# A change to a kernel

A Trainium2 kernel in raw Bass. Each change is traced through the code before it is run; then its result is given, and at the end why.

## The inputs

The reference program's inputs, by name, type and shape:

~~~text
x: float32 [32, 128, 128]
ctx_1024: float32 [32, 120, 128]
fside_BxSxS2_0: float32 [32, 128, 120]
mask_BxSxS2_ik1: int32 [32, 128, 120]
mask_1x1xSxS2_bk1: bool [1, 1, 128, 120]
g_xattn: float32 [2]
g_ffn: float32 [2]
L0_xattn_wq_k: float32 [128, 128]
L0_xattn_wq_b: float32 [128]
L0_xattn_wk_k: float32 [128, 128]
L0_xattn_wk_b: float32 [128]
L0_xattn_wv_k: float32 [128, 128]
L0_xattn_wv_b: float32 [128]
L0_xattn_wo_k: float32 [128, 128]
L0_xattn_wo_b: float32 [128]
L0_ffn_Wg: float32 [128, 8]
L0_ffn_W1: float32 [8, 128, 512]
L0_ffn_b1: float32 [8, 512]
L0_ffn_W2: float32 [8, 512, 128]
L0_ffn_b2: float32 [8, 128]
L1_xattn_w_q: float32 [128, 128]
L1_xattn_b_q: float32 [128]
L1_xattn_w_k: float32 [128, 128]
L1_xattn_b_k: float32 [128]
L1_xattn_w_v: float32 [128, 128]
L1_xattn_b_v: float32 [128]
L1_xattn_w_o: float32 [128, 128]
L1_xattn_b_o: float32 [128]
L1_ffn_Wg: float32 [8, 128]
L1_ffn_W1: float32 [8, 512, 128]
L1_ffn_b1: float32 [8, 512]
L1_ffn_Wo: float32 [128, 256]
L1_ffn_bo: float32 [128]
~~~

## The kernel

This version passes the check below. Parts that the changes do not touch are left out, as marked.

~~~python
from contextlib import ExitStack
import concourse.bass as bass
from concourse import mybir
B, S, S2, D = 32, 128, 120, 128
H = 16
DH = D // H
E = 8
HID0 = 512
HID1 = 256
TOPK = 2
TOKENS = B * S
CAP = -(-TOKENS * TOPK * 105 // (E * 100))
SLOTS = E * CAP
CB = 4
NCH = B // CB
CT = CB * S
CK = CB * S2
RING = 3
RING_Y = 8
PAIRS = H // 2
HALF = 64
SLOT_ROWS = 6 * DH
SHIFT_ROW = SLOT_ROWS
# ... lines 24 to 26 left out
SCALE = 1.0 / float(DH) ** 0.5
# ... lines 28 to 41 left out
RING_O = 8
# ... lines 43 to 50 left out
PAIRS_E = E // 2
R_UP, R_SG, R_GA, R_ACC = 3, 3, 4, 3
UNITS = B * PAIRS_E
class Waits:
    def __init__(self, eng):
        self.eng, self.stood = eng, {}
    def wait_ge(self, sem, value):
        if value > self.stood.get(sem.name, 0):
            self.stood[sem.name] = value
# ... lines 60 to 78 stand in the diff
SLOTS_ALL = after_slot(NCH - 1) + 29
def step_count(n, k):
    return n * ROUTE_STEPS + k if n < NCH else NCH * ROUTE_STEPS + (n - NCH) * WEIGH_STEPS + k
def flamingo(nc, t, out, scratch):
    top = ExitStack()
    def sem(name):
        return top.enter_context(nc.semaphore(name))
    def sems(name, n):
        return [sem(f"{name}{k}_") for k in range(n)]
# ... lines 88 to 124 left out
    vx = sb(top, "v_spread", [S2, 2, 4 * 128])
# ... lines 126 to 198 left out
    atts = (att0, att1)
    q_dram, k_dram, s_dram, den_dram, inv_dram = (scratch[n] for n in ("q", "k", "shift", "den", "inv"))
# ... lines 201 to 204 left out
    ld_first, ld_w, ld_rows = sem("ld_first"), sem("ld_w"), sems("ld_rows", 2)
    const, kop_zero, spread0, spread1 = sem("const"), sem("kop_zero"), sem("spread0"), sem("spread1")
    spare_in, ones_in = sem("spare_rows"), sems("ones_row", RING)
    cols_done, tanh_done, bo_done, run0 = sem("cols"), sem("tanh"), sem("bo"), sem("r_run0")
    ln_stats, ln_aggr, ln_pow, ln_rstd = sems("ln_stats", 2), sems("ln_aggr", 2), sems("ln_pow", 2), sems("ln_rstd", 2)
    ln_norm, ln_T, ln_Tout = sems("ln_norm", 2), sems("ln_T", 2), sems("ln_Tout", 2)
    mm_q, q_proj, q_part, q_left, q_out, q_in = sem("mm_q"), sem("q_proj"), sem("q_part"), sem("q_left"), sem("q_out"), sems("q_in", RING)
    mm_k, k_proj, k_part, k_left, k_out, k_in = sem("mm_k"), sem("k_proj"), sem("k_part"), sem("k_left"), sem("k_out"), sems("k_in", RING)
    x_bias, mm_v, v_done = sem("x_bias"), sem("mm_v"), sem("v_rows")
    mask_in, neg_done, group_in = sem("mask"), sem("neg"), sems("group", 2)
    score, row_max, shift_0, shift_part = sem("score"), sem("row_max"), sem("shift_0"), sem("shift_part")
# ... lines 216 to 222 stand in the diff
    gather, combine, ld_bo1, vbo_done = sems("gather", RING_Y), sem("combine"), sem("ld_bo1"), sem("f_bo")
    c_exp, f_xT, xT_out, xT_in, ld_last, f_less, ld_b1 = sem("c_exp"), sem("f_xT"), sem("xT_out"), sems("xT_in", 2), sems("ld_last", 2), sem("f_less"), sem("ld_b1")
    ld_f1, not_last_done, f_wh, f_wl, f_xh, f_xl = sem("ld_f1"), sem("not_last"), sem("f_wh"), sem("f_wl"), sem("f_xh"), sem("f_xl")
    f_up, f_sig, f_gated, f_sum, f_total = sem("f_up"), sem("f_sig"), sem("f_gated"), sem("f_sum"), sem("f_total")
    f_turn, f_gT, f_out, f_x, out_sem = sem("f_turn"), sem("f_gT"), sem("f_out"), sem("f_x"), sem("out")
# ... lines 228 to 244 left out
    def order_by_half(a):
        return a.rearrange("p (t i) -> p i t", i=2)
    def shift_parts_of(l, U, j):
        by_part = atts[l].sparts[:, U % 2].rearrange("p s h -> p (s h)").rearrange("p (i s t) -> p i s t", i=2, s=3)
        return by_part[:, :, j, :]
# ... lines 250 to 261 left out
    def tensor_program(pe):
        on = Waits(pe)
# ... lines 264 to 280 left out
        def project_q(C):
            bank = misc(("q", C), q_proj, C + 1)
            on.wait_ge(ln_Tout[0], C + 1)
            pe.matmul(bank[:, 0:CT], wq[:, C // NCH, :], xnT[:, 0, :], start=True, stop=True).then_inc(mm_q, 1)
# ... lines 285 to 314 left out
        def turn_shift(l, i):
            U = l * B + i
            bank = misc(("s", U), shift_To, U + 1)[0:3 * H, 0:S // 2].bitcast(BF16)
            on.wait_ge(shift_part, 2 * U + 2)
            pe.transpose(bank, atts[l].sparts[:, U % 2].rearrange("p s h -> p (s h)"), ident_b).then_inc(shift_T, 1)
# ... lines 320 to 332 left out
        def weighted_sums(l, i):
# ... lines 334 to 336 left out
            on.wait_ge(v_spread, (l + 1) * U - l * B + 1 + l)
            on.wait_ge(spread1, 4)
            on.wait_ge(o_raw, U)
            if l == 0:
                on.wait_ge(gate_v, 2 * U + 2)
                on.wait_ge(gate_p, 2 * U + 2)
                for g in range(4):
                    for j in range(4):
                        h, rows = 4 * j + g, slice(32 * j, 32 * j + 32)
                        pe.matmul(sums[rows], vx[:, k2, h * 32:(h + 1) * 32], atts[0].expG[:, k2, h, :], start=(g == 0), stop=(g == 3), skip_group_check=True)
                for g in range(4):
                    for j in range(4):
                        h, rows = 4 * j + g, slice(32 * j, 32 * j + 32)
                        ins = pe.matmul(others[rows], onesx[:, g, :], expT[:, k2, h, :], start=False, stop=(g == 3), skip_group_check=True)
# ... lines 351 to 360 stand in the diff
            C = l * NCH + c
            bank = misc(("o", C), x_new, C + 1)
            on.wait_ge(o_T, C + 1)
            for b in range(CB):
                for k in range(l + 1):
                    ins = pe.matmul(bank[:, b * D:(b + 1) * D], atts[l].oT[:, k, (CB * c + b) % RING_O, :], wo[:, l + k, :], start=(k == 0), stop=(k == l))
            ins.then_inc(mm_o, 1)
        def gate_logits(n):
            bank = misc(("gate", n), rt, step_count(n, 1))
# ... lines 370 to 373 left out
        def ranks(n):
# ... lines 375 to 382 left out
        def behind(l, s):
            for P in range(1, NCH + 2):
                o, at = s - start_slot(P), prep_at(P)
# ... lines 386 to 464 left out
        def ups1(w):
            i, c, b, p = of_unit(w)
            rows = slice(b * S, (b + 1) * S)
# ... lines 468 to 494 left out
        def expert1(w):
            i_turn, i_down = row_behind(w, 1, 3), row_behind(w, 2, 1)
            if i_turn is not None:
                turn1(i_turn)
            if i_down is not None:
                down1(i_down)
            if w < UNITS:
                ups1(w)
# ... lines 503 to 512 left out
    def scalar_program(act):
        on = Waits(act)
        def normalise_rows(who, n, c):
# ... lines 516 to 524 left out
            for b in range(CB):
                act.activation(xn[:, slot, b, :], x[:, c * CB + b, :], ACT.Identity, bias=r_s[:, 3, b:b + 1], scale=r_s[:, 2, b:b + 1]).then_inc(ln_norm[who], 1)
        def take_turned(who, n):
            on.wait_ge(ln_T[who], n + 1)
            if who == 0:
                on.wait_ge(mm_q, n)
            else:
                on.wait_ge(mm_gate, n)
            if who and n >= NCH:
                on.wait_ge(not_last_done, 1)
                on.wait_ge(xT_out, 16 * (n - NCH))
                act.activation(xTs[:, :], ps[:, bank_of[("T", who, n)], :], ACT.Identity, bias=ident[:, D - 1:D], scale=not_last[:, 0:1]).then_inc(f_xT, 1)
            act.copy(xnT[:, who, :], ps[:, bank_of[("T", who, n)], :]).then_inc(ln_Tout[who], 1)
        def take_projected(k, C):
            l = C // NCH
            f, p, dram_out, part, left = split_of(k, C)
            on.wait_ge(mm_k if k else mm_q, C + 1)
            on.wait_ge(cols_done, 2)
            on.wait_ge(left, 2 * C)
            act.activation(f, ps[:, bank_of[("k" if k else "q", C)], 0:CK if k else CT], ACT.Identity, bias=cols[:, 2 * l + k:2 * l + k + 1],
                           scale=1.0 if k else SCALE).then_inc(k_proj if k else q_proj, 1)
        def part0(k, C):
            f, p, dram_out, part, left = split_of(k, C)
            on.wait_ge(k_proj if k else q_proj, C + 1)
            on.wait_ge(dram_out, 48 * C)
            act.copy(p[:, 0, :], f).then_inc(part, 1)
        def part1(k, C):
            f, p, dram_out, part, left = split_of(k, C)
            on.wait_ge(left, 2 * C + 1)
            act.copy(p[:, 1, :], f).then_inc(part, 1)
        def make_gates():
# ... lines 556 to 568 stand in the diff
            on.wait_ge(shift_out[U % 2], 16 * (U // 2))
            act.copy(atts[l].spT[:, U % 2, :], ps[0:3 * H, bank_of[("s", U)], 0:S // 2].bitcast(BF16)).then_inc(shift_To, 1)
            on.wait_ge(shift_To, U + 1)
            if l:
                on.wait_ge(shift_in[U % 4], 32 * (U // 4))
            act.dma_start(s_dram[i], atts[l].spT[:, U % 2, :]).then_inc(shift_out[U % 2], 16)
        def exps(l, i, r):
            U = l * B + i
# ... lines 577 to 579 left out
            act.activation(atts[l].expT[:, k2, 4 * r:4 * r + 4, :], ps[0:S2, T_BANKS[G % 3], :].rearrange("p (h q) -> p h q", h=4), ACT.Exp).then_inc(exp_done, 1)
        def spread_v(l, i):
            U, (c, b) = l * B + i, divmod(i, CB)
            dst, v = vx[:, i % 2, :], v_rows[:, c % 2, b, :]
            rows = list(dst.ap[0])
            on.wait_ge(v_done, l * NCH + c + 1)
            on.wait_ge(spread0, 2)
            on.wait_ge(av, U - 1)
            if l == 0:
# ... lines 589 to 608 stand in the diff
                        part1(1, C)
# ... lines 610 to 619 stand in the diff
                        part1(0, C)
            for j in range(NCH):
# ... lines 622 to 629 stand in the diff
                if l == 1 and o == POST["exp"]:
                    on.wait_ge(rt, step_count(n, 8))
                    act.activation(cw[:, 1], cw[:, 0], ACT.Exp).then_inc(c_exp, 1)
                    act.activation(csum[:, 1, :], csum[:, 0, :], ACT.Exp).then_inc(c_exp, 1)
        def attention(l):
            if l == 0:
                take_projected(1, 0)
# ... lines 637 to 639 left out
            take_turned(0, l * NCH)
            if l == 0:
                make_gates()
            take_projected(0, l * NCH)
            part0(0, l * NCH)
# ... lines 645 to 656 stand in the diff
                    take_sums(l, i - LAG_AV)
                behind(l, s)
        def e_high(n):
# ... lines 660 to 662 left out
            act.copy(xeh[:, n % 2, 0:w], ps[:, TURN_BANKS[n % 2], 0:w]).then_inc(e_T_high, 1)
        def e_gelus(n):
# ... lines 665 to 667 left out
            for q in range(NC0):
                on.wait_ge(e_up, NC0 * n + q + 1)
                act.activation(hT[:, n % 2, q, 0:w], ps[:, H_BANKS[q], 0:w], ACT.Gelu_apprx_tanh, bias=b1[:, e_, q:q + 1]).then_inc(e_gelu, 1)
# ... lines 671 to 676 left out
        def high_weights(e_):
# ... lines 678 to 680 left out
            act.copy(vh[:, e_, :], vw[:, e_, :]).then_inc(f_wh, 1)
        def high_rows(c):
            on.wait_ge(xT_in[c % 2], 16 * (c // 2 + 1))
            on.wait_ge(f_up, 2 * PAIRS_E * CB * (c - 1))
            act.copy(xh[:, c % 2, :], xT1[:, c % 2, :]).then_inc(f_xh, 1)
        def expert1(w):
            i, c, b, p = of_unit(w)
            if w == 0:
                high_rows(0)
                high_weights(0)
                high_weights(1)
            if w < PAIRS_E - 1:
                high_weights(2 * w + 2)
                high_weights(2 * w + 3)
            if b == 1 and p == 0 and c + 1 < NCH:
                high_rows(c + 1)
            if w < UNITS:
                on.wait_ge(f_up, 2 * w + 2)
                on.wait_ge(f_gated, 2 * (w - R_SG) + 2)
                up = ps[:, 2 * (w % R_UP):2 * (w % R_UP) + 2, HID1:2 * HID1]
                act.activation(sg[:, w % R_SG, :].rearrange("p (k n) -> p k n", k=2), up, ACT.Sigmoid).then_inc(f_sig, 1)
            i_turn = row_behind(w, 1, 3)
            if i_turn is not None:
                on.wait_ge(f_turn, i_turn + 1)
                on.wait_ge(f_out, i_turn - 1)
# ... lines 706 to 715 stand in the diff
            expert1(w)
    def vector_program(dve):
        on = Waits(dve)
        def stat_rows(who, n, l, c):
# ... lines 720 to 722 left out
            else:
                on.wait_ge(x_new, l * NCH + c + 1)
# ... lines 725 to 731 left out
        def rstd(who, n):
# ... lines 733 to 739 left out
            dve.scalar_tensor_tensor(r, t_, 1.5, y, ALU.add, ALU.mult).then_inc(ln_rstd[who], 1)
            on.wait_ge(ln_rstd[who], 4 * n + 3)
            dve.scalar_tensor_tensor(m_r, m_v[:, :, 0], -1.0, r, ALU.mult, ALU.mult).then_inc(ln_rstd[who], 1)
        def take_v(C):
            l = C // NCH
            on.wait_ge(mm_v, C + 1)
            on.wait_ge(v_spread, CB * (C - 1) if C <= NCH else B + 2 * CB * (C - 1 - NCH))
            dve.tensor_tensor(v_rows[:, C % 2], ps[0:S2, bank_of[("v", C)], :].rearrange("p (b d) -> p b d", b=CB),
                              bv[0:S2, l:l + 1, :].broadcast_to([S2, CB, D]), ALU.add).then_inc(v_done, 1)
        def maxima(l, i, r):
            U = l * B + i
            G = 4 * U + r
            on.wait_ge(score, G + 1)
            on.wait_ge(shift_part, 2 * U - 2)
            dve.tensor_reduce(atts[l].shift[:, U % 2, 4 * r:4 * r + 4], ps[:, S_BANKS[G % 2], 0:4 * S2].rearrange("p (h k) -> p h k", h=4),
                              AX_X, ALU.max, negate=True).then_inc(row_max, 1)
        def gate(l, i, p):
# ... lines 757 to 763 left out
        def invert(l, c):
            C, a = l * NCH + c, atts[l]
            on.wait_ge(den_in[C % 2], 16 * (C // 2 + 1))
            on.wait_ge(inv_out, 16 * (C - 1))
            dve.reciprocal(a.inv[:, c % 2, :], a.den[:, c % 2, :]).then_inc(inverse, 1)
        def scale(l, c):
            C, a = l * NCH + c, atts[l]
            lo = (CB * c) % RING_O
            on.wait_ge(o_raw, l * B + CB * (c + 1))
            if l == 0:
                on.wait_ge(inv_in[c % 2], 16 * (c // 2 + 1))
# ... lines 775 to 781 stand in the diff
            C = l * NCH + c
            xs = x[:, c * CB:(c + 1) * CB, :]
            on.wait_ge(mm_o, C + 1)
            on.wait_ge(x_bias, CB * (C + 1))
            dve.scalar_tensor_tensor(xs, ps[:, bank_of[("o", C)], :].rearrange("p (b d) -> p b d", b=CB), tg_x[:, l:l + 1], xs, ALU.mult, ALU.add).then_inc(x_new, 1)
        def take_logits(n):
            on.wait_ge(mm_gate, n + 1)
            on.wait_ge(rt, step_count(n, 0))
            dve.tensor_copy(lg[:], ps[:, bank_of[("gate", n)], 0:CB * E].rearrange("p (b e) -> p b e", b=CB)).then_inc(rt, 1)
# ... lines 791 to 799 left out
        def one_hot(n):
# ... lines 801 to 807 left out
        def choose_sum(n):
            dve.tensor_tensor(gate_e[:, 0, :], mx8[:, :, 1], mx8[:, :, 0], ALU.subtract).then_inc(rt, 1)
            on.wait_ge(rt, step_count(n, 6))
            dve.tensor_tensor(oh_b[:], oh[:, 0], oh[:, 1], ALU.add).then_inc(rt, 1)
        def take_ranks(n):
            on.wait_ge(mm_rank, n + 1)
            for j in range(TOPK):
                dve.tensor_tensor(prod[:, j], oh[:, j], ps[:, bank_of[("rank", n)], 0:CB * E].rearrange("p (b e) -> p b e", b=CB), ALU.mult).then_inc(rt, 1)
        def positions(n):
            on.wait_ge(rt, step_count(n, 10))
            dve.tensor_reduce(pos[:], prod[:], AX_X, ALU.add).then_inc(rt, 1)
            dve.tensor_reduce(tot_f[:], oh_b[:].rearrange("p b e -> p e b"), AX_X, ALU.add).then_inc(rt, 1)
            on.wait_ge(r_exp, n + 1)
            dve.tensor_scalar(gate_e[:, 2, :], gate_e[:, 1, :], 1.0, None, ALU.add).then_inc(rt, 1)
            on.wait_ge(rt, step_count(n, 11))
            dve.tensor_scalar(keep[:], pos[:], float(CAP), None, ALU.is_lt).then_inc(rt, 1)
            dve.scalar_tensor_tensor(dest[:], ixf[:], float(CAP), pos[:], ALU.mult, ALU.add).then_inc(rt, 1)
            on.wait_ge(rt, step_count(n, 12))
            dve.tensor_tensor(run_f[:], run_f[:], tot_f[:], ALU.add).then_inc(rt, 1)
            on.wait_ge(rt, step_count(n, 13))
            dve.reciprocal(gate_e[:, 0, :], gate_e[:, 2, :]).then_inc(rt, 1)
        def slots(n):
# ... lines 830 to 832 left out
            dve.tensor_scalar(tmp[:], keep[:], -SKIP, SKIP, ALU.mult, ALU.add).then_inc(rt, 1)
# ... lines 834 to 838 left out
            dve.tensor_tensor(slot_put[:, :, sl], dest[:], tmp[:], ALU.add).then_inc(rt, 1)
# ... lines 840 to 849 left out
        def combination(c):
# ... lines 851 to 854 left out
            dve.tensor_reduce(csum[:, 2, :], cw[:, 1], AX_X, ALU.add).then_inc(rt, 1)
            on.wait_ge(rt, step_count(n, 9))
            dve.scalar_tensor_tensor(csum[:, 2, :], csum[:, 2, :], EPS_GATE, csum[:, 1, :], ALU.mult, ALU.add).then_inc(rt, 1)
            on.wait_ge(rt, step_count(n, 10))
            dve.tensor_scalar(csum[:, 2, :], csum[:, 2, :], 1.0, None, ALU.add).then_inc(rt, 1)
# ... lines 860 to 863 left out
            dve.tensor_tensor(cw[:, 3], cw[:, 2], oh[:, 0], ALU.add).then_inc(rt, 1)
            on.wait_ge(rt, step_count(n, 14))
            dve.tensor_tensor(comb[:, c], cw[:, 3], inverse, ALU.mult).then_inc(rt, 1)
        def add_bo(c):
            n = NCH + c
            on.wait_ge(rt, step_count(n, 15))
            dve.tensor_reduce(csum[:, 0, :], comb[:, c], AX_X, ALU.add).then_inc(rt, 1)
# ... lines 871 to 873 left out
            for b in range(CB):
                ins = dve.scalar_tensor_tensor(x[:, c * CB + b, :], vbo[:], csum[:, 0, b:b + 1], x[:, c * CB + b, :], ALU.mult, ALU.add)
            ins.then_inc(rt, 1)
        def add_y(i):
            on.wait_ge(gather[i % RING_Y], 32 * (i // RING_Y + 1))
            dve.scalar_tensor_tensor(x[:, i, :], got[:, i % RING_Y, 0, :], slot_w[:, 0, i:i + 1], x[:, i, :], ALU.mult, ALU.add).then_inc(combine, 1)
# ... lines 880 to 888 stand in the diff
                    invert(l, c)
                if s - out_slot(c) == OUT["scale"]:
                    scale(l, c)
            for P in range(1, NCH):
                o, C, at = s - start_slot(P), l * NCH + P, prep_at(P)
                if l == 1 and P == 2 and -5 <= o < -1:
                    add_y(CB * P + o + 5)
                if l == 1 and P > 2 and o in (-8, -6, -4, -2):
                    add_y(CB * P + (o + 8) // 2)
                if o == at["stat"]:
                    stat_rows(0, C, l, P)
                if o == at["rstd"]:
                    rstd(0, C)
            for j in range(NCH):
                o, n = s - after_slot(j), l * NCH + j
                if o == POST["stat"]:
# ... lines 905 to 912 stand in the diff
                    one_hot(n)
                    if l == 0:
                        choose_sum(n)
# ... lines 916 to 923 stand in the diff
                        slots(n)
                else:
                    if o == POST["weigh"]:
                        combination(j)
                    if o == POST["add_bo"]:
                        add_bo(j)
        def attention(l):
            for s in range(SLOTS_MAIN):
                i, r = divmod(s, 4)
                early(l, s)
                if i < B:
                    maxima(l, i, r)
                if l == 0 and r == 2 and 0 <= i - LAG_T < B:
# ... lines 937 to 944 stand in the diff
            on.wait_ge(e_up, NC0 * NG * (e_ - 1))
            dve.tensor_copy(w1h[:, e_ % 2], w1[:, e_]).then_inc(e_w, 1)
# ... lines 947 to 952 left out
        def e_take(n):
# ... lines 954 to 958 left out
            ins = dve.tensor_tensor(yb[:, n % 3, 0:full_, :], y3[:, 0:full_, :], b2[:, e_:e_ + 1, :].broadcast_to([128, full_, D]), ALU.add)
# ... lines 960 to 980 left out
        def take_out(i):
            on.wait_ge(f_out, i + 1)
            on.wait_ge(rt, step_count(NCH + i // CB, WEIGH_STEPS))
            dve.scalar_tensor_tensor(x[:, i, :], ps[:, bank_of[("down", i)], 0:D], tg_f[:, 1:2], x[:, i, :], ALU.mult, ALU.add).then_inc(f_x, 1)
        def expert1(w):
            i, c, b, p = of_unit(w)
            if w == 0:
                low_rows(0)
                low_weights(0)
                low_weights(1)
            if w < PAIRS_E - 1:
                low_weights(2 * w + 2)
                low_weights(2 * w + 3)
            if b == 1 and p == 0 and c + 1 < NCH:
                low_rows(c + 1)
            if w < UNITS:
                on.wait_ge(f_sig, w + 1)
                on.wait_ge(rt, step_count(NCH + c, 15))
                if p == 0:
                    dst = acc[:, i % R_ACC, :]
                    on.wait_ge(f_total, i - R_ACC + 1)
                else:
                    m = (PAIRS_E - 1) * i + p - 1
                    dst = ga[:, m % R_GA, :]
                    on.wait_ge(f_sum, m - R_GA + 1)
                for k in range(2):
                    half = slice(k * HID1, (k + 1) * HID1)
                    dve.scalar_tensor_tensor(dst[:, half], ps[:, 2 * (w % R_UP) + k, 0:HID1], comb[:, c, b, 2 * p + k:2 * p + k + 1],
                                             sg[:, w % R_SG, half], ALU.mult, ALU.mult).then_inc(f_gated, 1)
            i_down = row_behind(w, 2, 1)
            if i_down is not None:
                take_out(i_down)
# ... lines 1013 to 1045 left out
    def gpsimd_program(pool):
        on = Waits(pool)
# ... lines 1048 to 1057 left out
        def left0(k, C):
            f, p, dram_out, part, left = split_of(k, C)
            on.wait_ge(part, 2 * C + 1)
            pool.tensor_tensor(f, f, p[:, 0, :], ALU.subtract).then_inc(left, 1)
        def left1(k, C):
            f, p, dram_out, part, left = split_of(k, C)
# ... lines 1064 to 1081 left out
        def rest_of_shift(l, i):
            U, a = l * B + i, atts[l]
            on.wait_ge(shift_0, 2 * U + 1)
            pool.tensor_tensor(order_by_half(a.rest[:, U % 2]), order_by_half(a.shift[:, U % 2]), shift_parts_of(l, U, 0), ALU.subtract).then_inc(shift_part, 1)
            on.wait_ge(shift_0, 2 * U + 2)
            pool.tensor_tensor(shift_parts_of(l, U, 2), order_by_half(a.rest[:, U % 2]), shift_parts_of(l, U, 1), ALU.subtract).then_inc(shift_part, 1)
        def gate(l, i, p):
# ... lines 1089 to 1095 left out
        def send(c, m):
# ... lines 1097 to 1107 left out
        def behind(l, s):
            for P in range(1, NCH + 2):
                o, C, at = s - start_slot(P), l * NCH + P, prep_at(P)
# ... lines 1111 to 1117 left out
                if P < NCH:
# ... lines 1119 to 1124 left out
                    if o == at["bias"]:
# ... lines 1126 to 1132 left out
            for j in range(NCH):
                o = s - after_slot(j)
                if o == POST["power"]:
                    powers(1, l * NCH + j)
                if l == 0 and 0 <= o - POST["send"] < CB * TOPK:
                    send(j, o - POST["send"])
# ... lines 1139 to 1146 stand in the diff
                    gate(l, i - LAG_T, 1)
                behind(l, s)
        def less_last(e_):
# ... lines 1150 to 1152 left out
        def expert1(w):
            i, c, b, p = of_unit(w)
            if w >= UNITS:
                return
            if p > 0:
                m = (PAIRS_E - 1) * i + p - 1
                on.wait_ge(f_gated, 2 * w + 2)
                on.wait_ge(f_sum, m)
                pool.tensor_tensor(acc[:, i % R_ACC, :], acc[:, i % R_ACC, :], ga[:, m % R_GA, :], ALU.add).then_inc(f_sum, 1)
            if p == PAIRS_E - 1:
                on.wait_ge(f_sum, (PAIRS_E - 1) * (i + 1))
                on.wait_ge(f_turn, i - 1)
                pool.tensor_tensor(total[:, i % 2, :], acc[:, i % R_ACC, 0:HID1], acc[:, i % R_ACC, HID1:2 * HID1], ALU.add).then_inc(f_total, 1)
# ... lines 1166 to 1178 stand in the diff
        pool.memset(vx[:], 0.0).then_inc(spread0, 1)
        pool.memset(onesx[:], 0.0).then_inc(spread0, 1)
        on.wait_ge(spread0, 2)
# ... lines 1182 to 1191 left out
        for s in range(SLOTS_MAIN, SLOTS_ALL):
# ... lines 1193 to 1214 left out
    def sync_program(sp):
        on = Waits(sp)
# ... lines 1217 to 1227 left out
        def part_out(k, C, slot, part, count, same):
# ... lines 1229 to 1231 left out
            src = p[:, part:part + 1, :].broadcast_to([D, count, width]) if same else p[:, part:part + count, :]
            if C >= NCH:
                on.wait_ge((k_in if k else q_in)[(C - NCH) % RING], (32 if k else 64) * ((C - NCH) // RING + 1))
            sp.dma_start((k_dram if k else q_dram)[c][:, slot:slot + count, :], src).then_inc(dram_out, 16)
        def parts_out(k, C, p):
# ... lines 1237 to 1241 left out
            slot, part, count, same = (((0, 0, 3, True), (3, 1, 2, True), (5, 2, 1, True)) if k else
# ... lines 1243 to 1246 left out
        def fetch_q(C):
# ... lines 1248 to 1250 left out
            for i in range(2):
                rows = slice(HALF * i + SHIFT_ROW, HALF * i + SHIFT_ROW + 3)
                sp.dma_start(qop[rows, r, :, :], t["zeros"][0:3]).then_inc(q_in[r], 16)
            on.wait_ge(q_out, 48 * (C + 1))
            for i in range(2):
                sp.dma_start(qop[HALF * i:HALF * i + SLOT_ROWS, r, :, :],
                             q_dram[c].rearrange("(t i d) s n -> i (d s) t n", i=2, d=DH)[i]).then_inc(q_in[r], 16)
        def fetch_k(C):
            r, c = C % RING, C % NCH
            ring_free(C)
            on.wait_ge(k_out, 48 * (C + 1))
            on.wait_ge(ones_in[r], 32)
            for i in range(2):
                sp.dma_start(kop[HALF * i:HALF * i + SLOT_ROWS, r, :, i, :],
                             k_dram[c].rearrange("(t i d) s n -> i (d s) t n", i=2, d=DH)[i]).then_inc(k_in[r], 16)
# ... lines 1266 to 1274 left out
        def put_shift(l, i):
# ... lines 1276 to 1278 left out
            for par in range(2):
                src = s_dram[i][par * 3 * PAIRS:(par + 1) * 3 * PAIRS, :].rearrange("(s t) q -> s t q", s=3)
                sp.dma_start(qop[HALF * par + SHIFT_ROW:HALF * par + SHIFT_ROW + 3, (l * NCH + c) % RING, :, b * S:(b + 1) * S], src).then_inc(shift_in[U % 4], 16)
        def zero_slots(k):
            flat = scratch["xe"].rearrange("n d -> (n d)")
            at = k * 128 * 1024
            w = min(1024, (SLOTS * D - at) // 128)
            sp.dma_start(flat[at:at + w * 128].rearrange("(p n) -> p n", p=128), t["zero_rows"][:, 0:w]).then_inc(zeroed, 16)
# ... lines 1287 to 1292 left out
        def send_den(l, c):
            C, o, lo = l * NCH + c, atts[l].oT, (CB * c) % RING_O
            on.wait_ge(o_raw, l * B + CB * (c + 1))
            for j in range(4):
# ... lines 1297 to 1305 stand in the diff
            on.wait_ge(inverse, C - 1)
            sp.dma_start(atts[l].den[:, c % 2, :], den_dram[c].rearrange("h b q -> (h b q)").rearrange("(p n) -> p n", p=128)).then_inc(den_in[C % 2], 16)
        def send_inverse(l, c):
            C = l * NCH + c
            on.wait_ge(inverse, C + 1)
            sp.dma_start(inv_dram[c].rearrange("h b q -> (h b q)").rearrange("(p n) -> p n", p=128), atts[l].inv[:, c % 2, :]).then_inc(inv_out, 16)
        def fetch_inverse(l, c):
            C, src, rden = l * NCH + c, inv_dram[c], atts[l].rden
            on.wait_ge(inv_out, 16 * (C + 1))
            on.wait_ge(o_T, C - 1 - l)
            if l == 0:
# ... lines 1317 to 1326 stand in the diff
        def fetch_xT(c):
            on.wait_ge(xT_out, 16 * (c + 1))
            on.wait_ge(f_xh, c - 1)
            on.wait_ge(f_xl, c - 1)
            sp.dma_start(xT1[:, c % 2, :], scratch["xT"][c]).then_inc(xT_in[c % 2], 16)
        def behind(l, s):
            for c in range(NCH):
                o = s - out_slot(c)
                if o == OUT["den_out"]:
                    send_den(l, c)
                if o == OUT["den_in"]:
                    fetch_den(l, c)
                if o == OUT["rden_out"]:
# ... lines 1340 to 1351 left out
            for P in range(1, NCH + 2):
                o, C, at = s - start_slot(P), l * NCH + P, prep_at(P)
                with_k, with_q = l == 0 or 1 < P < NCH, P < NCH
                if with_k and o in at["k_out"]:
                    parts_out(1, C, at["k_out"].index(o))
                if with_q and o in at["q_out"]:
                    parts_out(0, C, at["q_out"].index(o))
                if with_q and o == at["q_fetch"]:
                    fetch_q(C)
                if with_k and o == at["k_fetch"]:
# ... lines 1362 to 1365 left out
                if s % 16 == 12:
                    load_group(s // 16 + 1)
            if l == 1 and s % 8 == 0 and 0 < s // 8 <= E:
                bias_row(s // 8 - 1)
                if s // 8 + 1 < E:
                    last_row(s // 8 + 1)
# ... lines 1372 to 1378 stand in the diff
            e_, a, w = JOBS[n]
            full_, part_ = group_rows(n)
# ... lines 1381 to 1395 left out
        def experts0():
            on.wait_ge(x_new, NCH)
            sp.dma_start(b1[:], t["b1"]).then_inc(ld_w2, 16)
            sp.dma_start(b2[:], t["b2"].partition_broadcast(128)).then_inc(ld_w2, 16)
            for k, (lo, hi) in enumerate(((0, 1), (1, E))):
                sp.dma_start(w1[:, lo:hi], t["w1"][:, lo:hi]).then_inc(ld_e[k], 16)
                sp.dma_start(w2[:, lo:hi], t["w2"][:, lo:hi]).then_inc(ld_e[k], 16)
            e_fetch(0)
            e_fetch(1)
            for n in range(NJ):
                if n + 2 < NJ:
                    e_fetch(n + 2)
                if n >= 1:
                    e_store(n - 1)
            e_store(NJ - 1)
        def store(i, n):
            on.wait_ge(f_x, i + n)
            sp.dma_start(out[:, i:i + n, :], x[:, i:i + n, :]).then_inc(out_sem, 16)
        for dst, src in ((x[:, 0:CB, :], t["x"][:, 0:CB, :]), (ctxT[:, 0:CK], t["ctxT"][:, 0:CK]), (wk[:], t["wk"]),
                         (cols[:], t["cols"]), (ident[:], t["ident"]), (wq[:], t["wq"])):
            sp.dma_start(dst, src).then_inc(ld_first, 16)
        for dst, src in ((g_in, t["g"].partition_broadcast(S)), (bo, t["bo"].partition_broadcast(S)), (wv, t["wv"]),
                         (bv, t["bv"].partition_broadcast(S)), (cbf, t["cbf"]), (wo, t["wo"]), (iota8, t["iota8"]), (wg, t["wg"])):
            sp.dma_start(dst[:], src).then_inc(ld_w, 16)
# ... lines 1420 to 1437 left out
        for dst, src in ((vw, "f1_w1"), (vo, "f1_wo")):
            sp.dma_start(dst[:], t[src]).then_inc(ld_f1, 16)
# ... lines 1440 to 1445 left out
            parts_out(0, NCH, p)
        fetch_q(NCH)
        attention(1)
        for s in range(SLOTS_MAIN, SLOTS_ALL):
            behind(1, s)
        for c in range(NCH - 1):
            if c + 2 < NCH:
                fetch_xT(c + 2)
            store(c * CB, CB)
        for i in range(B - CB, B):
            store(i, 1)
        on.wait_ge(out_sem, 16 * (NCH - 1 + CB))
    with nc.Block() as block:
        block.tensor(tensor_program)
# ... lines 1460 to 1465 left out
def kernel(**inputs):
# ... lines 1467 to 1472 left out
    import ml_dtypes
    bf = ml_dtypes.bfloat16
# ... lines 1475 to 1482 stand in the diff
        "ctxT": c(a["ctx_1024"].reshape(B * S2, D).T),
        "groupT": c(a["fside_BxSxS2_0"].transpose(2, 0, 1)),
# ... lines 1485 to 1487 left out
        "mask1T": c(a["mask_1x1xSxS2_bk1"][0, 0].T),
        "wq": c(np.stack([a["L0_xattn_wq_k"], a["L1_xattn_w_q"].T], 1)),
        "wk": c(np.stack([a["L0_xattn_wk_k"], a["L1_xattn_w_k"].T], 1)),
        "wv": c(np.stack([a["L0_xattn_wv_k"], a["L1_xattn_w_v"].T], 1)),
        "wo": c(np.stack([a["L0_xattn_wo_k"], wo1[0], wo1[1]], 1)),
# ... lines 1493 to 1515 left out
    scratch = {
        "q": nc.dram_tensor("scratch_q", (NCH, D, 6, CT), BF16, kind="Internal").ap(),
        "k": nc.dram_tensor("scratch_k", (NCH, D, 6, CK), BF16, kind="Internal").ap(),
        "shift": nc.dram_tensor("scratch_shift", (B, 3 * H, S), BF16, kind="Internal").ap(),
        "xe": nc.dram_tensor("scratch_xe", (SLOTS, D), F32, kind="Internal").ap(),
        "den": nc.dram_tensor("scratch_den", (NCH, H, CB, S), F32, kind="Internal").ap(),
        "inv": nc.dram_tensor("scratch_inv", (NCH, H, CB, S), F32, kind="Internal").ap(),
# ... lines 1523 to 1528 left out
~~~

## The check

Each version is built for the chip and then run in the instruction-level simulator with its race detector on. The run must end, and the outputs must be finite and agree with the reference within bounds. A version can fail by a data race, a semaphore race, a deadlock, NaN or inf, wrong values, a read of memory that it has not written, or a refusal by the build. The simulator fills memory that was never written with NaN and refuses most reads of bytes that still belong to an earlier tile.

## Change 1, to the kernel above

~~~diff
--- before.py
+++ after.py
@@ -60,19 +60,19 @@
             self.eng.wait_ge(sem, value)
 def start_slot(P):
     return {1: 0, 2: 5}.get(P, 16 * (P - 2))
-NEAR = dict(k_project=0, k_take=0, k_part0=1, k_left0=1, k_part1=2, k_left1=2, k_out=(1, 2, 3), k_fetch=12,
-            stat=0, power=1, rstd=2, norm=3, turn=4, turned=4, bias=8,
-            q_project=5, q_take=5, q_part0=6, q_left0=6, q_part1=7, q_left1=7, q_out=(6, 7, 8), q_fetch=12)
-FAR = dict(k_project=0, k_take=0, k_part0=2, k_left0=3, k_part1=5, k_left1=6, k_out=(4, 7, 9), k_fetch=14,
-           stat=0, power=2, rstd=4, norm=6, turn=9, turned=9, bias=10,
-           q_project=11, q_take=11, q_part0=13, q_left0=14, q_part1=16, q_left1=17, q_out=(15, 18, 20), q_fetch=22)
+NEAR = dict(k_project=0, k_take=1, k_part0=1, k_left0=1, k_part1=2, k_left1=2, k_out=(1, 2, 3), k_fetch=12,
+            stat=0, power=1, rstd=2, norm=3, turn=4, turned=5, bias=8,
+            q_project=5, q_take=6, q_part0=6, q_left0=6, q_part1=7, q_left1=7, q_out=(6, 7, 8), q_fetch=12)
+FAR = dict(k_project=0, k_take=1, k_part0=2, k_left0=3, k_part1=5, k_left1=6, k_out=(4, 7, 9), k_fetch=14,
+           stat=0, power=2, rstd=4, norm=6, turn=9, turned=10, bias=10,
+           q_project=11, q_take=12, q_part0=13, q_left0=14, q_part1=16, q_left1=17, q_out=(15, 18, 20), q_fetch=22)
 def prep_at(P):
     return NEAR if P == 1 else FAR
-POST = dict(stat=0, power=2, rstd=4, norm=6, turn=9, turned=9, gate=11, logits=11, top=13, one_hot=14, exp=15,
-            ranks=15, take_ranks=15, positions=18, slots=19, send=20, weigh=17, add_bo=18)
+POST = dict(stat=0, power=2, rstd=4, norm=6, turn=9, turned=10, gate=11, logits=12, top=13, one_hot=14, exp=15,
+            ranks=15, take_ranks=16, positions=18, slots=19, send=20, weigh=17, add_bo=18)
 def out_slot(c):
     return 4 * (CB * c + CB - 1 + LAG_AV) + 3
-OUT = dict(den_out=1, den_in=2, invert=4, rden_out=5, rden_in=6, scale=9, project=10, add=11)
+OUT = dict(den_out=1, den_in=4, invert=7, rden_out=8, rden_in=11, scale=15, project=16, add=17)
 def after_slot(j):
     return out_slot(j) + OUT["add"] + 1
 SLOTS_MAIN = 4 * STEPS
@@ -216,7 +216,7 @@
     shift_T, shift_To, shift_out, shift_in = sem("shift_T"), sem("shift_To"), sems("shift_out", 2), sems("shift_in", 4)
     logit_T, exp_done, gate_v, gate_p, v_spread, av = sem("logit_T"), sem("exp"), sem("gate_v"), sem("gate_p"), sem("spread_v"), sem("av")
     o_raw, den_out, den_in, inverse, inv_out, inv_in = sem("o_raw"), sem("den_out"), sems("den_in", 2), sem("inverse"), sem("inv_out"), sems("inv_in", 2)
-    o_T, mm_o, x_new, spread2, inv_zero = sem("o_T"), sem("out_project"), sem("x_new"), sem("spread2"), sem("inv_zero")
+    o_T, mm_o, x_new, spread2 = sem("o_T"), sem("out_project"), sem("x_new"), sem("spread2")
     mm_gate, mm_rank, rt, r_exp, zeroed, scatter = sem("gate_mm"), sem("rank_mm"), sem("r_step"), sem("r_exp"), sem("zero_slots"), sems("scatter", 2)
     ld_w2, ld_e, e_in, e_T, e_T_high, e_T_low = sem("ld_w2"), sems("ld_e", 2), sems("xe_in", 3), sem("e_T"), sem("e_T_high"), sem("e_T_low")
     e_w, e_up, e_gelu, e_down, e_y, y_out = sem("e_w"), sem("e_up"), sem("e_gelu"), sem("e_down"), sem("e_y"), sems("y_out", 3)
@@ -351,10 +351,10 @@
             else:
                 for g in range(3):
                     for j in range(4):
-                        h, rows = 3 * j + g, slice(32 * j, 32 * j + 32)
+                        h, rows = 4 * j + g, slice(32 * j, 32 * j + 32)
                         pe.matmul(sums[rows], vx[:, k2, h * 32:(h + 1) * 32], expT[:, k2, h, :], start=(g == 0), stop=(g == 2), skip_group_check=True)
                 for j in range(4):
-                    h, rows = 12 + j, slice(32 * j, 32 * j + 32)
+                    h, rows = 4 * j + 3, slice(32 * j, 32 * j + 32)
                     ins = pe.matmul(others[rows], vx[:, k2, h * 32:(h + 1) * 32], expT[:, k2, h, :], start=False, stop=True, skip_group_check=True)
             ins.then_inc(av, 1)
         def out_project(l, c):
@@ -556,13 +556,15 @@
             on.wait_ge(ld_w, 128)
             act.activation(tg_x[:, :], g_in[:, 0:2], ACT.Tanh).then_inc(tanh_done, 1)
             act.activation(tg_f[:, :], g_in[:, 2:4], ACT.Tanh).then_inc(tanh_done, 1)
-        def split_shift(l, i):
+        def split_shift(l, i, part):
             U = l * B + i
+            if part == 1:
+                on.wait_ge(shift_part, 2 * U + 1)
+                act.copy(shift_parts_of(l, U, 1), order_by_half(atts[l].rest[:, U % 2])).then_inc(shift_0, 1)
+                return
             on.wait_ge(row_max, 4 * U + 4)
             on.wait_ge(shift_T, U - 1)
             act.copy(shift_parts_of(l, U, 0), order_by_half(atts[l].shift[:, U % 2])).then_inc(shift_0, 1)
-            on.wait_ge(shift_part, 2 * U + 1)
-            act.copy(shift_parts_of(l, U, 1), order_by_half(atts[l].rest[:, U % 2])).then_inc(shift_0, 1)
         def take_shift(l, i):
             U = l * B + i
             on.wait_ge(shift_T, U + 1)
@@ -589,20 +591,31 @@
                 act.copy(bass.AP(dst.tensor, dst.offset, [rows, [128, 4], [40, 4], [1, DH]]), v.rearrange("p (j g d) -> p j g d", j=4, g=4)).then_inc(v_spread, 1)
             else:
                 on.wait_ge(spread2, 4)
-                act.copy(bass.AP(dst.tensor, dst.offset, [rows, [96, 4], [40, 3], [1, DH]]), v[:, 0:96].rearrange("p (j g d) -> p j g d", j=4, g=3)).then_inc(v_spread, 1)
-                act.copy(bass.AP(dst.tensor, dst.offset + 12 * 32, [rows, [32, 4], [1, DH]]), v[:, 96:128].rearrange("p (j d) -> p j d", j=4)).then_inc(v_spread, 1)
+                v = v.rearrange("p (j g d) -> p j g d", j=4, g=4)
+                act.copy(bass.AP(dst.tensor, dst.offset, [rows, [128, 4], [40, 3], [1, DH]]), v[:, :, 0:3, :]).then_inc(v_spread, 1)
+                act.copy(bass.AP(dst.tensor, dst.offset + 96, [rows, [128, 4], [1, DH]]), v[:, :, 3, :]).then_inc(v_spread, 1)
         def take_sums(l, i):
             U = l * B + i
             on.wait_ge(av, U + 1)
             on.wait_ge(mm_o, l * NCH + i // CB - 1)
             on.wait_ge(den_out, 64 * (l * NCH + i // CB - 1))
             act.copy(atts[l].oT[:, :, i % RING_O, :], ps[:, BANK_AV, 0:2 * S].rearrange("p (k q) -> p k q", k=2)).then_inc(o_raw, 1)
+        def early(l, s):
+            for P in range(1, NCH + 2):
+                o, C, at = s - start_slot(P), l * NCH + P, prep_at(P)
+                if (l == 0 or 1 < P < NCH) and o == at["k_take"]:
+                    take_projected(1, C)
+                if P < NCH and o == at["turned"]:
+                    take_turned(0, C)
+                if P < NCH and o == at["q_take"]:
+                    take_projected(0, C)
+            for j in range(NCH):
+                if s - after_slot(j) == POST["turned"]:
+                    take_turned(1, l * NCH + j)
         def behind(l, s):
             for P in range(1, NCH + 2):
                 o, C, at = s - start_slot(P), l * NCH + P, prep_at(P)
                 if l == 0 or 1 < P < NCH:
-                    if o == at["k_take"]:
-                        take_projected(1, C)
                     if o == at["k_part0"]:
                         part0(1, C)
                     if o == at["k_part1"]:
@@ -610,10 +623,6 @@
                 if P < NCH:
                     if o == at["norm"]:
                         normalise_rows(0, C, P)
-                    if o == at["turned"]:
-                        take_turned(0, C)
-                    if o == at["q_take"]:
-                        take_projected(0, C)
                     if o == at["q_part0"]:
                         part0(0, C)
                     if o == at["q_part1"]:
@@ -622,8 +631,6 @@
                 o, n = s - after_slot(j), l * NCH + j
                 if o == POST["norm"]:
                     normalise_rows(1, n, j)
-                if o == POST["turned"]:
-                    take_turned(1, n)
                 if l == 0 and o == POST["exp"]:
                     on.wait_ge(rt, step_count(n, 7))
                     act.activation(gate_e[:, 1, :], gate_e[:, 0, :], ACT.Exp).then_inc(r_exp, 1)
@@ -645,12 +652,15 @@
             part1(0, l * NCH)
             for s in range(SLOTS_MAIN):
                 i, r = divmod(s, 4)
+                if r == 2 and 0 <= i - 1 < B:
+                    take_shift(l, i - 1)
+                early(l, s)
+                if r == 0 and 0 <= i - 1 < B:
+                    split_shift(l, i - 1, 0)
                 if 0 <= i - LAG_T < B:
                     exps(l, i - LAG_T, r)
-                if i < B and r == 3:
-                    split_shift(l, i)
-                if r == 1 and 0 <= i - 1 < B:
-                    take_shift(l, i - 1)
+                if r == 0 and 0 <= i - 1 < B:
+                    split_shift(l, i - 1, 1)
                 if r == 2 and 0 <= i - LAG_T < B:
                     spread_v(l, i - LAG_T)
                 if r == 3 and 0 <= i - LAG_AV < B:
@@ -706,10 +716,12 @@
                 act.copy(gT[:, i_turn % 2, :], ps[:, bank_of[("turn", i_turn)], 0:2 * S]).then_inc(f_gT, 1)
         attention(0)
         for s in range(SLOTS_MAIN, SLOTS_ALL):
+            early(0, s)
             behind(0, s)
         experts0()
         attention(1)
         for s in range(SLOTS_MAIN, SLOTS_ALL):
+            early(1, s)
             behind(1, s)
             expert1(s - SLOTS_MAIN)
         for w in range(SLOTS_ALL - SLOTS_MAIN, UNITS + 2 * PAIRS_E):
@@ -775,7 +787,7 @@
                 o = a.oT[:, 0, lo:lo + CB, :]
                 dve.tensor_tensor(o, o, a.rden[:, c % 2, :].rearrange("p (b q) -> p b q", b=CB), ALU.mult).then_inc(o_T, 1)
             else:
-                on.wait_ge(inv_in[0], 16 * NCH // 2 + 128 * (c + 1))
+                on.wait_ge(inv_in[0], 16 * NCH // 2 + 32 * (c + 1))
                 o = a.oT[:, :, lo:lo + CB, :]
                 dve.tensor_tensor(o, o, a.rden[:].rearrange("p k (b q) -> p k b q", b=CB), ALU.mult).then_inc(o_T, 1)
         def add_out(l, c):
@@ -880,9 +892,15 @@
             on.wait_ge(combine, 2 * i + 1)
             dve.scalar_tensor_tensor(x[:, i, :], got[:, i % RING_Y, 1, :], slot_w[:, 1, i:i + 1], x[:, i, :], ALU.mult, ALU.add).then_inc(combine, 1)
         def early(l, s):
+            if 0 < s < 16 * NCH and s % 16 == 13 and s // 16 + 1 < NCH:
+                take_v(l * NCH + s // 16 + 1)
             for c in range(NCH):
                 if s - out_slot(c) == OUT["add"]:
                     add_out(l, c)
+                if s - after_slot(c) == POST["logits"]:
+                    take_logits(l * NCH + c)
+                if l == 0 and s - after_slot(c) == POST["take_ranks"]:
+                    take_ranks(c)
         def behind(l, s):
             for c in range(NCH):
                 if s - out_slot(c) == OUT["invert"]:
@@ -905,8 +923,6 @@
                     stat_rows(1, n, l, j)
                 if o == POST["rstd"]:
                     rstd(1, n)
-                if o == POST["logits"]:
-                    take_logits(n)
                 if o == POST["top"]:
                     top_two(n)
                 if o == POST["one_hot"]:
@@ -916,8 +932,6 @@
                     else:
                         top_exponents(j)
                 if l == 0:
-                    if o == POST["take_ranks"]:
-                        take_ranks(n)
                     if o == POST["positions"]:
                         positions(n)
                     if o == POST["slots"]:
@@ -937,8 +951,6 @@
                     gate(l, i - LAG_T, 0)
                 if l == 0 and r == 3 and 0 <= i - LAG_T < B:
                     gate(l, i - LAG_T, 1)
-                if s % 16 == 12 and s // 16 + 1 < NCH:
-                    take_v(l * NCH + s // 16 + 1)
                 behind(l, s)
         def split_low0(e_):
             on.wait_ge(ld_e[min(e_, 1)], 32)
@@ -1139,8 +1151,8 @@
         def attention(l):
             for s in range(SLOTS_MAIN):
                 i, r = divmod(s, 4)
-                if i < B and r == 3:
-                    rest_of_shift(l, i)
+                if r == 0 and 0 <= i - 1 < B:
+                    rest_of_shift(l, i - 1)
                 if l == 0 and r == 2 and 0 <= i - LAG_T < B:
                     gate(l, i - LAG_T, 0)
                 if l == 0 and r == 3 and 0 <= i - LAG_T < B:
@@ -1166,13 +1178,12 @@
         def spread_again():
             on.wait_ge(av, B)
             pool.memset(vx[:], 0.0).then_inc(spread2, 1)
-            pool.memset(atts[1].rden[:], 0.0).then_inc(inv_zero, 1)
             on.wait_ge(spread2, 1)
             v = vx[:, 0, :]
             rows = list(v.ap[0])
-            pool.memset(bass.AP(v.tensor, v.offset + 24, [rows, [96, 4], [33, 3]]), 1.0).then_inc(spread2, 1)
-            pool.memset(bass.AP(v.tensor, v.offset + 512 + 24, [rows, [96, 4], [33, 3]]), 1.0).then_inc(spread2, 1)
-            pool.memset(bass.AP(v.tensor, v.offset + 12 * 32 + 24, [rows, [512, 2], [32, 4]]), 1.0).then_inc(spread2, 1)
+            pool.memset(bass.AP(v.tensor, v.offset + 24, [rows, [128, 4], [33, 3]]), 1.0).then_inc(spread2, 1)
+            pool.memset(bass.AP(v.tensor, v.offset + 512 + 24, [rows, [128, 4], [33, 3]]), 1.0).then_inc(spread2, 1)
+            pool.memset(bass.AP(v.tensor, v.offset + 96 + 24, [rows, [512, 2], [128, 4]]), 1.0).then_inc(spread2, 1)
         pool.memset(half_c[:], -0.5).then_inc(const, 1)
         clear_ring(0)
         clear_ring(1)
@@ -1297,9 +1308,9 @@
                 if l == 0:
                     sp.dma_start(den_dram[c][4 * j:4 * j + 4], o[32 * j:32 * j + 4, 1, lo:lo + CB, :]).then_inc(den_out, 16)
                 elif j < 3:
-                    sp.dma_start(den_dram[c][j:12:3], o[24 + j:128:32, 0, lo:lo + CB, :]).then_inc(den_out, 16)
+                    sp.dma_start(den_dram[c][j:H:4], o[24 + j:128:32, 0, lo:lo + CB, :]).then_inc(den_out, 16)
                 else:
-                    sp.dma_start(den_dram[c][12:16], o[24:128:32, 1, lo:lo + CB, :]).then_inc(den_out, 16)
+                    sp.dma_start(den_dram[c][3:H:4], o[24:128:32, 1, lo:lo + CB, :]).then_inc(den_out, 16)
         def fetch_den(l, c):
             C = l * NCH + c
             on.wait_ge(den_out, 64 * (C + 1))
@@ -1317,10 +1328,8 @@
                 sp.dma_start(rden[:, c % 2, :], bass.AP(src.tensor, src.offset, [[CT, H], [0, DH], [1, CT]])).then_inc(inv_in[c % 2], 16)
             else:
                 on.wait_ge(o_T, C)
-                on.wait_ge(inv_zero, 1)
-                for j in range(4):
-                    sp.dma_start(rden[32 * j:32 * j + 24, 0, :], bass.AP(src.tensor, src.offset + 3 * j * CT, [[CT, 3], [0, DH], [1, CT]])).then_inc(inv_in[0], 16)
-                    sp.dma_start(rden[32 * j:32 * j + 8, 1, :], bass.AP(src.tensor, src.offset + (12 + j) * CT, [[0, DH], [1, CT]])).then_inc(inv_in[0], 16)
+                sp.dma_start(rden[:, 0, :], bass.AP(src.tensor, src.offset, [[CT, H], [0, DH], [1, CT]])).then_inc(inv_in[0], 16)
+                sp.dma_start(rden[:, 1, :], bass.AP(src.tensor, src.offset + 3 * CT, [[4 * CT, 4], [0, 32], [1, CT]])).then_inc(inv_in[0], 16)
         def send_xT(c):
             on.wait_ge(f_xT, c + 1)
             sp.dma_start(scratch["xT"][c], xTs[:, :]).then_inc(xT_out, 16)
@@ -1372,7 +1381,7 @@
         def attention(l):
             for s in range(SLOTS_MAIN):
                 i, r = divmod(s, 4)
-                if r == 1 and 0 <= i - 1 < B:
+                if r == 3 and 0 <= i - 1 < B:
                     put_shift(l, i - 1)
                 behind(l, s)
         def e_fetch(n):
@@ -1475,8 +1484,8 @@
     f = np.float32
     eye = np.eye(128)
     wo1 = np.zeros((2, 4, 32, D), f)
-    wo1[0, :, 0:24] = a["L1_xattn_w_o"].T[0:96].reshape(4, 24, D)
-    wo1[1, :, 0:8] = a["L1_xattn_w_o"].T[96:128].reshape(4, 8, D)
+    wo1[0, :, 0:24] = a["L1_xattn_w_o"].T.reshape(4, 32, D)[:, 0:24]
+    wo1[1, :, 0:8] = a["L1_xattn_w_o"].T.reshape(4, 32, D)[:, 24:32]
     wo1 = wo1.reshape(2, 128, D)
     arrays = {
         "x": c(a["x"].transpose(1, 0, 2)),
~~~

### Trace

1. Hunks in order.
- Slot tables: `k_take`, `turned`, `q_take`, `logits` and `take_ranks` move one slot later. OUT stretches to invert=7, rden_out=8, rden_in=11, scale=15, project=16, add=17.
- `inv_zero` goes.
- Tensor, layer 1: heads 3j+g and 12+j become 4j+g and 4j+3.
- Scalar: `split_shift` in two parts; `spread_v` addresses; new `early`; `take_shift` moves to r==2.
- Vector: `inv_in[0]` threshold 128 to 32 per chunk; `take_v`, `take_logits` and `take_ranks` go to `early`.
- Pool: `rest_of_shift` at r==0 of the next i; `rden` memset removed; ones in `vx` moved.
- Sync: den rows, `fetch_inverse` with two DMAs, `put_shift` at r==3.
- Host: `wo1` rows.

2. Does the new head layout agree everywhere? Head h reads `vx` columns 32h. For h=4j+g that is 128j+32g. Values inside the block sit at 8g, so the address is 128j+40g, matching `[128, 4], [40, 3], [1, DH]`. Ones at 24+g give 128j+33g+24, matching `[128, 4], [33, 3]`. Head 4j+3 starts at 128j+96: values at `dst.offset + 96`, ones at 96+24 with step 128, and step 512 for both slots. The largest value address is 384+96+7=487, and the last ones column is 384+120=504, below 512. The source `v[:, :, 3, :]` is columns 32j+24..31, head 4j+3. All agree.

3. Do denominators and weights follow? Partition 32J+24+j, half 0, holds head 4J+j, and `den_dram[c][j:H:4]` names j, j+4, j+8, j+12. For j=3, partitions 24, 56, 88, 120 of half 1 go to heads 3, 7, 11, 15. All sixteen rows are written by four DMAs, so `64 * (C + 1)` still counts them. On the host, `reshape(4, 32, D)[:, 0:24]` is heads 4j..4j+2, and 24:32 is head 4j+3. The order matches the sums.

4. Is `rden` in layer 1 fully written without its memset? The first DMA covers partitions 0..127 of half 0: `[CT, H], [0, DH]` gives head p//8, and p=32j+8g+d gives 4j+g. The second has offset 3·CT, step 4·CT and 32 repeats: head 4j+3 on all 32 partitions. 4·32=128 rows, so no byte is left as NaN. Rows 24..26 of each 32-row block of half 0 hold denominators times a finite inverse, rows 27..31 hold zeros, and `wo1[0]` is zero there. Rows 8..31 of half 1 are finite because the matmul writes all 32 rows from a zeroed `vx`.

5. Counts: `inv_in[0]` gets four increments of 16 in layer 0 (c=0,2,4,6), 64 = 16·8//2. Layer 1 adds 32 per chunk: c=0 needs 96, c=3 needs 192, c=7 needs 320. Could chunk c+1 fill the count for c? `on.wait_ge(o_T, C)` holds the fetch until the scale of the previous chunk, so only one pair is in flight. The same wait (8 at c=0) follows every layer 0 scale, and the fetch follows the layer 1 inverse, so lost `inv_zero` ordering is covered. `spread2` still totals 1+3=4.

6. `others` uses `start=False` after g=0 of `sums` on all four quadrants. The Trainium skill's PSUM page says such a first matmul clears the bank's bits on its quadrants and a later write without it overwrites where the bit is clear. The three-head group covers all four j as before.

7. Shift chain for unit U. Scalar at slot 4(i+1): part 0 raises `shift_0` to 2U+1; exps; part 1 waits `shift_part` 2U+1. Pool waits 2U+1, writes rest, then waits 2U+2. U=0 gives 1,1,2,2; U=33 gives 67,67,68,68. `maxima` waits 2U-2, both pool steps of U-2, at slot 4i against pool slot 4(i-1). `shift`, `rest` and `sparts` keep their reuse waits. Unit 31 lands in slots 128..131, inside the main loop, which must reach i-LAG_T=31 with a lag of at least 2 for the passing chain.

8. Can part 1, now behind `exps`, deadlock with `turn_shift`? Exps of that slot need the tensor engine's logits. The slot of `turn_shift` is left out; the old scalar consumer was r==1, and the old paired events share slots, which suggests r==1, one slot after the new split. `take_shift` at r==2 and `put_shift` at r==3 follow. No cycle shows in printed lines.

9. Do delayed releases starve the misc banks? Near case, slot 5, assuming two misc banks: shift of unit 0, q of P=1 and k of P=2 may all be allocated. T of P=1 is released by `early` in slot 5. The shift bank is released first thing in scalar slot 6, then q, then k. Scalar slot 5 has no exps, so nothing closes a cycle. In steady slots `take_shift` and `early` precede exps and maxima, so a release needs only work already issued.

10. Tail of layer 1: `expert1` on scalar waits `f_up` of w, which the tensor engine issues after its turn and down. With the last out slot as O, misc uses are T at O+11, gate at O+13, o at O+16, T at O+27, gate at O+29: never two in a slot. One of these plus one turn or down takes two banks, whose earlier users were released in prior slots. If turn and down shared a slot this would be tighter; `row_behind` is left out, but its arguments 3 and 1 suggest different p.

11. oT ring: project of c lies at 16c+31+4·LAG_AV; `take_sums` for i=4c+8, which waits `mm_o`, at 16c+35+4·LAG_AV. Scale is one slot before project, and the inverse fetch four before that. The order holds, though by only four slots.

12. Route steps: logits 12, top 13, one_hot 14, exp 15, take_ranks 16, positions 18, slots 19. The next chunk's logits come at 28, so `rt` increments stay in sequence. `take_v` at slot 16(P-1)+13 is later than before, in front of maxima, and still waits `v_spread`. `SLOTS_ALL` grows with `add`, and scalar tail loops call `early`. Projection parts run in `behind`, after `early` of the same slot.

13. The riskiest new access is the fully overwritten `rden` with its memset gone; `on.wait_ge(o_T, C)` and the 32-per-chunk threshold close it. The remaining doubt is in unseen tensor slots for `turn_shift` and misc allocation, where a deadlock would be the failure. The forecast is a pass.

Verdict before the run: it passes the check (chance of passing: 85 in 100).

### Result

The version deadlocked.

~~~text
DeadlockException: Deadlock detected!
simulate(): machine quiescent with 8 timeline(s) still parked — deadlock:
  Core 0: ACT waits for SP, SP waits for ACT.
  Core 0: ACT is stuck at I-9574 (TensorCopy, kernel.py:695): xT_in0_ (Sem221) is 16 and must be >= 32. SP I-15883 (DMACopy, kernel.py:1340) would add 16, but comes 2 instructions after I-15879, where SP is stuck; 2 more instructions would add to it.
  Core 0: SP is stuck at I-15879 (DMACopy, kernel.py:1335): f_xT (Sem219) is 7 and must be >= 8. ACT I-9587 (Activation, kernel.py:536) would add 1, but comes 8 instructions after I-9574, where ACT is stuck.
  Core 0: PL is stuck at I-14513 (TensorTensor, kernel.py:1173): f_gated (Sem235) is 40 and must be >= 44. DVE I-12648 (TensorScalarPtr, kernel.py:1020) would add 1, but comes 2 instructions after I-12645, where DVE is stuck; 215 more instructions would add to it.
  Core 0: PE is stuck at I-6333 (EventSemaphore, just before kernel.py:486): f_x (Sem241) is 3 and must be >= 4. DVE I-12655 (TensorScalarPtr, kernel.py:996) would add 1, but comes 7 instructions after I-12645, where DVE is stuck; 28 more instructions would add to it.
  Core 0: DVE is stuck at I-12645 (TensorTensor, kernel.py:992): f_xh (Sem231) is 2 and must be >= 3. ACT I-9574 (TensorCopy, kernel.py:695) would add 1, but ACT is stuck at it; 5 more instructions would add to it.
~~~

## Trying a fix

ACT's line 695 is `high_rows(2)`: it wants `xT_in0_` at 32, the second even fetch. That is `fetch_xT(2)`, issued by SP only after its whole slot loop, hence behind `send_xT(7)`, where SP wants `f_xT` 8. ACT raises the eighth in `take_turned(1, 15)`. Unit 20 (c=1, b=1, p=0) calls `high_rows(2)` in tail slot 20. Assuming `STEPS` is B + LAG_AV, `after_slot(7)` is tail slot 17 and `turned` is 27; before the change they were 11 and 20, just ahead of unit 20's copy. `OUT["add"]` from 11 to 17 set it off, and `turned` 10 adds one. DVE, PE and Pool only follow. The repair can place chunk 2's fetch before `send_xT(7)`, keeping the longer slots. Chunk 3 is needed at unit 36, after that send, so its fetch may stay.

~~~diff
--- before.py
+++ after.py
@@ -1458,6 +1458,8 @@
         for s in range(SLOTS_MAIN, SLOTS_ALL):
             behind(1, s)
+            if s == after_slot(NCH - 1):
+                fetch_xT(2)
         for c in range(NCH - 1):
-            if c + 2 < NCH:
+            if c > 0 and c + 2 < NCH:
                 fetch_xT(c + 2)
             store(c * CB, CB)
~~~

SP now fetches chunk 2 in tail slot 17, with `STEPS` as assumed. Its waits need `send_xT(2)` and the copies of chunk 0, made at unit 0, so no later slot is required. Fetches 0 and 1 likely precede it. The fetch count and its reuse waits are unchanged. The remaining risk is a fault in the later tail, with turned rows at 27 and gate at 28 as assumed, which this deadlock hid. Chance of passing: 86 in 100.

The patched version passed the check.

The run confirms that issuing `fetch_xT(2)` before `send_xT(7)` ends the deadlock and that no later fault shows; it does not settle STEPS, and the patched version was not run on a chip. The patch cures the cycle and keeps the longer slots. The try guessed, and said so, at STEPS and at where fetches 0 and 1 stand. The fetch is tied to `after_slot(NCH - 1)`, so a further stretch could bring the cycle back, for chunk 3 too.

## Why change 1 failed

A queue runs in program order, so a wait closes a cycle when the increment it needs stands, on the other engine, behind a wait for something later on its own. That follows from the printed order of the programs and `wait_ge`. Before the change only slot placement protected these lines: with STEPS as assumed, both fell in tail slot 20, where `behind` ran before `expert1`. The cycle lies in per-engine order and semaphores, so a chip would hang too (not run); the Trainium skill, "Debugging Trainium Hangs", lists unsatisfiable semaphore waits as a cause.

The trace in hindsight. No step visited the Sync tail. Step 10 took up the layer 1 tail but checked only misc banks and the tensor engine's turns. Step 12 noted "`SLOTS_ALL` grows with `add`" and that scalar tails call `early`, without asking which waits now stand behind the longer tail. Step 13 then placed the remaining doubt in `turn_shift` and bank allocation, which are no part of the reported cycle.

The printed code held most of the answer: `expert1(s - SLOTS_MAIN)` does not move with the slot tables, while the eighth raise of `f_xT`, which the send in front of `fetch_xT` waits for, does, by 6+1=7 slots. The unprinted STEPS left a doubt but should not have silenced the question. SLOTS_MAIN is a multiple of 4 beyond `out_slot(7)`, so the smallest choice puts chunk 7's `turned` at 27 and one more step puts it at 23, both past 20, while two more would give 19, which is before it.

To carry over. When a slot table is stretched and another sequence is indexed from a fixed slot in the same loop, compare the new slot of each increment with the fixed slot of each wait. Include DMAs that another queue issues only after its whole loop.
